# A change to a kernel

A Trainium2 kernel in Tile for eight cores. Each change is traced through the code before it is run; then its result is given, and at the end why.

## The inputs

From the reference program:

~~~python
kernel_name = 'mk_adaln_d1_jaxref_r4_30316a'
~~~

The reference program's inputs, by name, type and shape, before any split over the cores:

~~~text
L0_attn_u: bfloat16 [4, 1024, 256]
L0_attn_Wq: bfloat16 [256, 256]
L0_attn_bq: bfloat16 [256]
L0_attn_Wk: bfloat16 [256, 256]
L0_attn_bk: bfloat16 [256]
L0_attn_Wv: bfloat16 [256, 256]
L0_attn_bv: bfloat16 [256]
L0_attn_ssm_k_kernel: bfloat16 [256, 512]
L0_attn_ssm_k_D: bfloat16 [256]
L0_attn_ssm_kernel: bfloat16 [32, 512]
L0_attn_D: bfloat16 [32]
L0_attn_Wo: bfloat16 [256, 256]
L0_attn_bo: bfloat16 [256]
L0_ffn_Wr: bfloat16 [256, 8]
L0_ffn_W1: bfloat16 [8, 256, 1024]
L0_ffn_W2: bfloat16 [8, 1024, 256]
L0_c: bfloat16 [4, 256]
L0_wmod: bfloat16 [256, 1536]
~~~

## The kernel

This version passes the check below.

~~~python
import concourse.bass as bass
from concourse import mybir
BF = mybir.dt.bfloat16
F32 = mybir.dt.float32
AF = mybir.ActivationFunctionType
ALU = mybir.AluOpType
AX = mybir.AxisListType
SYNC = mybir.DependencyInfo(mybir.DependencyClass.Sync, mybir.DependencyReason.DATA)
GROUP = [list(range(8))]
CAP = 96
NE = 8
def input_shard_spec():
    al = ("core_a", "core_b", "hbm")
    ab = ("core_a", "core_b")
    return {
        "L0_attn_u": (ab, "hbm", None),
        "L0_c": (ab, None),
        "L0_attn_ssm_k_kernel": (al, None),
        "L0_attn_ssm_k_D": (al,),
        "L0_attn_ssm_kernel": (al, None),
        "L0_attn_D": (al,),
        "L0_attn_bv": (al,),
        "L0_attn_bq": (al,),
    }
def kernel(tc, ins, outs):
    nc = tc.nc
    mm = nc.tensor.matmul
    def after(later, earlier):
        tc.add_manual_dep(later.ins, earlier.ins.name, SYNC, reason="DMA pacing")
    with tc.manual_schedule(engines={mybir.EngineType.PE}), tc.sbuf_pool(name="sb", bufs=1) as sb, tc.psum_pool(name="ps", bufs=4) as pp:
        atc = tc.sbuf_pool(name="at", bufs=1)
        at = atc.__enter__()
        wac = tc.sbuf_pool(name="wa", bufs=2)
        wa = wac.__enter__()
        def bank(tag="A", dt=F32):
            return pp.tile([128, 512 if dt == F32 else 1024], dt, tag="bank" + tag, name="bank" + tag,
                           bufs={"A": 4, "B": 2, "C": 2}[tag])
        kp = at.tile([36, 768], BF, name="kp")
        dd = at.tile([36, 1], BF, name="dd")
        mk = at.tile([36, 512], BF, name="mk")
        x = sb.tile([128, 4, 256], BF, name="x")
        nc.vector.memset(kp[:], 0.0)
        wz = sb.tile([128, 512], BF, name="wz")
        nc.vector.memset(wz[:], 0.0)
        nc.sync.dma_start(out=x[:], in_=ins["L0_attn_u"][0].rearrange("(k p) d -> p k d", p=128))
        nc.scalar.dma_start(out=mk[0:32], in_=ins["L0_attn_ssm_k_kernel"][:, :])
        nc.sync.dma_start(out=dd[0:32], in_=ins["L0_attn_ssm_k_D"][:, None])
        cT = sb.tile([128, 2], BF, name="cT")
        wmod = at.tile([128, 2, 1536], BF, name="wmod")
        wmv = ins["L0_wmod"][:, :].rearrange("(k p) f -> p k f", p=128)
        wn = {}
        for n in ("Wk", "Wv", "Wq", "Wo"):
            wn[n] = at.tile([128, 2, 256], BF, name="n" + n)
        def load_w(n):
            return nc.scalar.dma_start(out=wn[n][:], in_=ins["L0_attn_" + n][:, :].rearrange("(k p) d -> p k d", p=128))
        nc.sync.dma_start(out=cT[:], in_=ins["L0_c"][0].rearrange("(k p) -> p k", p=128))
        load_w("Wk")
        nc.scalar.preload_act_table_set("natural_log_exp_and_others")
        nc.sync.dma_start(out=mk[32:36], in_=ins["L0_attn_ssm_kernel"][:, :])
        nc.scalar.dma_start(out=wmod[:, :, 0:512], in_=wmv[:, :, 0:512])
        nc.sync.dma_start(out=dd[32:36], in_=ins["L0_attn_D"][:, None])
        bia = sb.tile([128, 4, 256], BF, name="bia")
        wr = sb.tile([128, 2, 8], BF, name="wr")
        def load_b(j, n):
            src = ins["L0_attn_" + n]
            nc.scalar.dma_start(out=bia[:, j, :], in_=src[None, :].broadcast_to([128, 256]))
        load_b(0, "bk")
        load_w("Wv")
        load_w("Wq")
        bvq = sb.tile([128, 2, 32], BF, name="bvq")
        nc.scalar.dma_start(out=bvq[:, 0, :], in_=ins["L0_attn_bv"][None, :].broadcast_to([128, 32]))
        nc.scalar.dma_start(out=bvq[:, 1, :], in_=ins["L0_attn_bq"][None, :].broadcast_to([128, 32]))
        def warm(n):
            b_ = bank("B")
            for _ in range(n):
                mm(b_[:], wz[:, 0:128], wz[:], start=True, stop=True)
        kpd = nc.dram_tensor("kpd", [36, 768], BF)
        nc.vector.tensor_copy(kp[0:32, 127:639], mk[0:32])
        nc.vector.tensor_tensor(kp[0:32, 127:128], mk[0:32, 0:1], dd[0:32], op=ALU.add)
        nc.sync.dma_start(out=kpd[0:32, :], in_=kp[0:32])
        nc.scalar.copy(kp[32:36, 128:640], mk[32:36, ::-1])
        nc.gpsimd.tensor_tensor(kp[32:36, 639:640], mk[32:36, 0:1], dd[32:36], op=ALU.add)
        nc.sync.dma_start(out=kpd[32:36, :], in_=kp[32:36])
        T1 = at.tile([128, 32, 640], BF, name="T1")
        T2 = at.tile([128, 4, 640], BF, name="T2")
        kpt = kpd[:, :].tensor
        chain = []
        def paced(out, in_, depth=3):
            i_ = nc.sync.dma_start(out=out, in_=in_)
            if len(chain) >= depth:
                after(i_, chain[-depth])
            chain.append(i_)
            return i_
        def toep(dst, row, n):
            return paced(dst, bass.AP(tensor=kpt, offset=row * 768, ap=[[1, 128], [768, n], [1, 640]]))
        for i in range(4):
            toep(T1[:, 2 * i:2 * i + 2, :], 2 * i, 2)
        toep(T2[:, 0:2], 32, 2)
        toep(T2[:, 2:4], 34, 2)
        for i in range(4, 8):
            toep(T1[:, 2 * i:2 * i + 2, :], 2 * i, 2)
        for i in range(8, 16):
            toep(T1[:, 2 * i:2 * i + 2, :], 2 * i, 2)
        paced(wmod[:, :, 512:1024], wmv[:, :, 512:1024])
        paced(wmod[:, :, 1024:1536], wmv[:, :, 1024:1536])
        paced(wn["Wo"][:], ins["L0_attn_Wo"][:, :].rearrange("(k p) d -> p k d", p=128))
        W1 = sb.tile([128, NE, 2, 1024], BF, name="W1")
        W2 = sb.tile([128, NE, 8, 256], BF, name="W2")
        for e in range(NE):
            paced(W1[:, e], ins["L0_ffn_W1"][e].rearrange("(k p) f -> p k f", p=128), 2)
            paced(W2[:, e], ins["L0_ffn_W2"][e].rearrange("(k p) f -> p k f", p=128), 2)
        IJ = sb.tile([128, 256], BF, name="IJ")
        ones = sb.tile([128, 128], BF, name="ones")
        tri = sb.tile([128, 128], BF, name="tri")
        eps = sb.tile([128, 1], F32, name="eps")
        nc.gpsimd.memset(IJ[:], 0.0)
        nc.gpsimd.affine_select(out=IJ[:, 0:128], in_=IJ[:, 0:128], compare_op=ALU.not_equal, fill=1.0,
                                base=0, pattern=[[-1, 128]], channel_multiplier=1)
        nc.gpsimd.affine_select(out=IJ[:, 128:256], in_=IJ[:, 128:256], compare_op=ALU.not_equal, fill=1.0,
                                base=-127, pattern=[[1, 128]], channel_multiplier=1)
        nc.gpsimd.dma_start(out=bia[:, 3, :], in_=ins["L0_attn_bo"][None, :].broadcast_to([128, 256]))
        nc.gpsimd.dma_start(out=wr[:], in_=ins["L0_ffn_Wr"][:, :].rearrange("(k p) e -> p k e", p=128))
        nc.vector.memset(ones[:], 1.0)
        nc.vector.memset(eps[:], 1e-5)
        nc.gpsimd.affine_select(out=tri[:], in_=ones[:], compare_op=ALU.is_gt, fill=0.0,
                                base=0, pattern=[[1, 128]], channel_multiplier=-1)
        iof = sb.tile([128, CAP], F32, name="iof")
        io = sb.tile([128, CAP], BF, name="io")
        nc.gpsimd.iota(iof[:], pattern=[[1, CAP]], base=0, channel_multiplier=0, allow_small_or_imprecise_dtypes=True)
        nc.gpsimd.tensor_copy(io[:], iof[:])
        tie = sb.tile([128, 2, 8], F32, name="tie")
        nc.gpsimd.iota(tie[:], pattern=[[0, 2], [1, 8]], base=0, channel_multiplier=0, allow_small_or_imprecise_dtypes=True)
        nc.gpsimd.tensor_scalar(tie[:], tie[:], -(2.0 ** -16), None, op0=ALU.mult)
        th = sb.tile([128, 2], F32, name="th")
        sil = sb.tile([128, 2], F32, name="sil")
        nc.vector.tensor_scalar(th[:], cT[:], -1.0, 80.0, op0=ALU.mult, op1=ALU.min)
        nc.scalar.activation(th[:], th[:], AF.Exp)
        nc.vector.tensor_scalar(th[:], th[:], 1.0, None, op0=ALU.add)
        nc.vector.reciprocal(th[:], th[:])
        nc.vector.tensor_tensor(sil[:], cT[:], th[:], op=ALU.mult)
        s3 = sb.tile([128, 3, 2], BF, name="s3")
        nc.vector.tensor_copy(s3[:, 0], sil[:])
        modc = sb.tile([128, 8], F32, name="modc")
        def mod_cols(j0, dst):
            ps_ = bank("B")
            for i in range(4):
                j, h = j0 + i // 2, i % 2
                for k in range(2):
                    mm(ps_[:, i:i + 1], wmod[:, k, j * 256 + h * 128:j * 256 + h * 128 + 128], s3[:, 0, k:k + 1],
                       start=(k == 0), stop=(k == 1))
            nc.vector.tensor_copy(modc[:, dst:dst + 2], ps_[:, 0:2])
            nc.vector.tensor_scalar(modc[:, dst + 2:dst + 4], ps_[:, 2:4], 1.0, None, op0=ALU.add)
        WT = {}
        def transpose_w(dst, blocks):
            pt = bank("B", BF)
            for i, blk in enumerate(blocks):
                nc.tensor.transpose(pt[:, i * 128:i * 128 + 128], blk, IJ[:, 0:128])
            nc.scalar.copy(dst[:], pt[:, 0:512].rearrange("p (a b) -> p a b", a=2))
        warm(7)
        for n in ("Wk", "Wv", "Wq"):
            WT[n] = at.tile([128, 2, 256], BF, name="T" + n)
            transpose_w(WT[n], [wn[n][:, eh, dh * 128:dh * 128 + 128] for dh in range(2) for eh in range(2)])
            if n == "Wk":
                warm(3)
        mod_cols(0, 0)
        def layernorm(src, dst, nm, ks):
            st = sb.tile([128, 4, 6], F32, name="st" + nm)
            mv = sb.tile([128, 4, 2], F32, name="mv" + nm)
            rs = sb.tile([128, 4], F32, name="rs" + nm)
            for k in ks:
                nc.vector.bn_stats(st[:, k, :], src[:, k, :])
                nc.vector.bn_aggr(mv[:, k, :], st[:, k, :])
            a, b = ks[0], ks[-1] + 1
            nc.scalar.activation(rs[:, a:b], mv[:, a:b, 1], AF.Ln, bias=eps[:])
            nc.scalar.activation(rs[:, a:b], rs[:, a:b], AF.Exp, scale=-0.5)
            for k in ks:
                nc.vector.tensor_scalar(dst[:, k, :], src[:, k, :], mv[:, k, 0:1], rs[:, k:k + 1],
                                        op0=ALU.subtract, op1=ALU.mult)
        z1 = at.tile([128, 4, 256], BF, name="z1")
        hT = at.tile([128, 2, 4, 2, 128], BF, name="hT")
        layernorm(x, z1, "1a", (0, 1))
        layernorm(x, z1, "1b", (2, 3))
        for kp_ in range(2):
            for dh in range(2):
                b_ = bank()
                for k2 in range(2):
                    k = kp_ * 2 + k2
                    mm(b_[:, k2 * 256:k2 * 256 + 256], z1[:, k, dh * 128:dh * 128 + 128], IJ[:], start=True, stop=True)
                o = hT[:, dh, 2 * kp_:2 * kp_ + 2]
                i_ = b_[:].rearrange("p (a b c) -> p a b c", a=2, b=2)
                if dh:
                    nc.vector.tensor_scalar(o, i_, modc[:, 2 + dh:3 + dh], modc[:, dh:dh + 1], op0=ALU.mult, op1=ALU.add)
                else:
                    nc.scalar.activation(o, i_, AF.Identity, scale=modc[:, 2 + dh:3 + dh], bias=modc[:, dh:dh + 1])
        ks_ = at.tile([128, 8, 4, 32], BF, name="ks")
        vs_ = at.tile([128, 8, 4, 64], BF, name="vs")
        kr = at.tile([128, 8, 4, 32], BF, name="kr")
        vr = at.tile([128, 8, 4, 64], BF, name="vr")
        def a2a(o, i, pat="R P S F -> S P R F", stream=None):
            with tc.collective(replica_groups=GROUP, shared_outs=[o], sems=1, stream=stream) as cc:
                (r,) = cc.sems
                inc = cc.remote_dma_broadcast_einops(o, i, remote_sem=r, rearrange=pat)
                cc.wait_inc(r, inc, acquire=[o])
        for j, (n, v) in enumerate((("Wk", 1), ("Wv", 0), ("Wq", 1))):
            for kp_ in range(2):
                b_ = bank()
                for k2 in range(2):
                    k = kp_ * 2 + k2
                    o = b_[:, k2 * 256:k2 * 256 + 256]
                    for dh in range(2):
                        mm(o, hT[:, dh, k, v, :], WT[n][:, dh, :], start=(dh == 0), stop=(dh == 1))
                if j == 0:
                    for k2 in range(2):
                        nc.vector.tensor_tensor(ks_[:, :, 2 * kp_ + k2, :],
                                                b_[:, k2 * 256:k2 * 256 + 256].rearrange("p (s c) -> p s c", s=8),
                                                bia[:, j, :].rearrange("p (s c) -> p s c", s=8), op=ALU.add)
                else:
                    eng = nc.scalar.copy if kp_ == 0 else nc.vector.tensor_copy
                    eng(vs_[:, :, 2 * kp_:2 * kp_ + 2, 32 * (j - 1):32 * j].rearrange("p s k c -> p k s c"),
                        b_[:].rearrange("p (k s c) -> p k s c", k=2, s=8))
            if j == 0:
                a2a(kr[:].rearrange("p s k c -> p s (k c)"), ks_[:].rearrange("p s k c -> p s (k c)"), stream="k")
        a2a(vr[:].rearrange("p s k c -> p s (k c)"), vs_[:].rearrange("p s k c -> p s (k c)"))
        kv_ = kr[:].rearrange("p (b h) k c -> p b (h k) c", b=4)
        vv_ = vr[:].rearrange("p (b h) k c -> p b (h k) c", b=4)
        v2 = at.tile([128, 32, 4, 8], BF, name="v2")
        q2 = at.tile([128, 2, 32, 4, 2, 2], BF, name="q2")
        k2 = at.tile([128, 32, 32], BF, name="k2")
        kvt = at.tile([128, 4, 8, 8, 32], BF, name="kvt")
        y2 = sb.tile([128, 2, 8, 2, 4, 8], BF, name="y2")
        yr = sb.tile([128, 2, 2, 8, 32], BF, name="yr")
        def kconv(hh):
            b_ = bank("C")
            bv = b_[:, 0:256].rearrange("p (c b i) -> p c b i", c=8, b=4)
            for cc_ in range(8):
                c = hh * 8 + cc_
                for d in range(5):
                    mm(bv[:, cc_, :, d:8], T1[:, c, 128 * d:128 * d + 128], kv_[:, :, 0:8 - d, c],
                       start=(d == 0), stop=(d == 4))
            nc.scalar.copy(k2[:, hh * 8:hh * 8 + 8, :], b_[:, 0:256].rearrange("p (c b) -> p c b", c=8))
            hs = slice(hh * 8, hh * 8 + 8)
            nc.vector.tensor_tensor(v2[:, hs].rearrange("p c b i -> p (b i) c"),
                                    vv_[:, :, :, hs].rearrange("p b i c -> p (b i) c"),
                                    bvq[:, 0, None, hs].broadcast_to([128, 32, 8]), op=ALU.add)
            for p in range(2):
                nc.gpsimd.tensor_tensor(q2[:, p, hs].rearrange("p c b h k -> p (b h) k c"),
                                        vr[:, :, 2 * p:2 * p + 2, 32 + hh * 8:40 + hh * 8],
                                        bvq[:, None, None, 1, hs].broadcast_to([128, 8, 2, 8]), op=ALU.add)
            nc.vector.tensor_tensor(kvt[:, hh], k2[:, hh * 8:hh * 8 + 8, None, :].broadcast_to([128, 8, 8, 32]),
                                    v2[:, None, hh * 8:hh * 8 + 8].rearrange("p o c b i -> p o c (b i)").broadcast_to([128, 8, 8, 32]),
                                    op=ALU.mult)
        PARTS = {0: [(0, [0, 1, 4, 5]), (1, [1]), (1, [4, 5]), (2, [4, 5]), (3, [4, 5]), (4, [4, 5])],
                 1: [(0, [2, 3, 6, 7]), (1, [2, 3, 6, 7]), (2, [2, 3, 6, 7]), (3, [3]), (3, [6, 7]), (4, [6, 7])]}
        def conv(hh, p):
            yb = wa.tile([128, 8, 8, 16], BF, tag="yb", name="yb")
            kvv = kvt[:, hh].rearrange("p a c (b i) -> p (a c b) i", b=4)
            kv4 = kvt[:, hh].rearrange("p a c (b h k) -> p (a c b) h k", b=4, h=2)
            for n in range(2):
                b_ = bank()
                bv = b_[:].rearrange("p (m h k) -> p m h k", h=2, k=2)
                rows = slice(n * 128, n * 128 + 128)
                mms = PARTS[p]
                for ii, (d, blks) in enumerate(mms):
                    l_ = T2[:, hh, 128 * (4 - d):128 * (4 - d) + 128]
                    h0, k0 = blks[0] // 4, blks[0] % 4 % 2
                    if len(blks) == 4:
                        o = bv
                        r_ = kv4[:, rows, :, blks[0] - d:blks[0] - d + 2]
                    elif len(blks) == 2:
                        o = bv[:, :, h0, :]
                        r_ = kvv[:, rows, blks[0] - d:blks[0] - d + 2]
                    else:
                        o = bv[:, :, h0, k0]
                        r_ = kvv[:, rows, blks[0] - d]
                    mm(o, l_, r_, start=(ii == 0), stop=(ii == len(mms) - 1))
                nc.scalar.copy(yb[:, 4 * n:4 * n + 4], b_[:].rearrange("p (a c i) -> p a c i", a=4, c=8))
                if n == 0:
                    yield
            qb = q2[:, p, hh * 8:hh * 8 + 8].rearrange("p a b h k -> p a (b h k)")[:, :, None, :]
            nc.vector.tensor_tensor(yb[:], yb[:], qb.broadcast_to([128, 8, 8, 16]), op=ALU.mult)
            t4 = wa.tile([128, 4, 8, 16], BF, tag="t4", name="t4")
            nc.vector.tensor_tensor(t4[:], yb[:, 0:4], yb[:, 4:8], op=ALU.add)
            t2 = wa.tile([128, 2, 8, 16], BF, tag="t2", name="t2")
            nc.vector.tensor_tensor(t2[:], t4[:, 0:2], t4[:, 2:4], op=ALU.add)
            nc.vector.tensor_tensor(y2[:, p, :, :, hh, :].rearrange("p s k n -> p n (s k)"), t2[:, 0], t2[:, 1], op=ALU.add)
        def run(g, n=99):
            for _ in range(n):
                if next(g, "end") == "end":
                    return
        def send_y(p):
            a2a(yr[:, p], y2[:, p].rearrange("p s k h n -> p s k (h n)"), "R P S K F -> S P K R F")
        gab = sb.tile([128, 512], F32, name="gab")
        gmx = at.tile([128, 512], F32, name="gmx")
        xb = sb.tile([128, 4, 256], F32, name="xb")
        WoT = sb.tile([128, 2, 256], BF, name="WoT")
        wop = at.tile([128, 2, 32, 8], BF, name="wop")
        rem = sb.tile([128, 2], F32, name="rem")
        sbc = at.tile([128, 6, 128], BF, name="sbc")
        def prep():
            for i in range(1, 3):
                nc.vector.tensor_tensor(sil[:] if i == 2 else rem[:], rem[:] if i == 2 else sil[:], s3[:, i - 1], op=ALU.subtract)
                nc.vector.tensor_copy(s3[:, i], sil[:] if i == 2 else rem[:])
            nc.vector.tensor_copy(sbc[:], s3[:].rearrange("p a b -> p (a b)")[:, :, None].broadcast_to([128, 6, 128]))
            mod_cols(3, 4)
            gps = bank("B")
            for i, j in enumerate((2, 5)):
                for m in range(6):
                    mm(gps[:, i * 256:i * 256 + 256], sbc[:, m, :], wmod[:, m % 2, j * 256:j * 256 + 256],
                       start=(m == 0), stop=(m == 5))
            nc.scalar.activation(gmx[:], gps[:], AF.Abs, scale=2.0)
            nc.vector.tensor_scalar(gab[:], gps[:], 0.0, 0.5, op0=ALU.is_ge, op1=ALU.subtract)
            nc.vector.scalar_tensor_tensor(gab[:], gmx[:], 0.5, gab[:], op0=ALU.max, op1=ALU.mult)
            nc.gpsimd.tensor_copy(wop[:], wn["Wo"][:].rearrange("p e (n h) -> p e h n", n=8))
            nc.gpsimd.tensor_tensor(gmx[:, 0:256], bia[:, 3, :], gab[:, 0:256], op=ALU.mult)
            nc.gpsimd.tensor_tensor(xb[:], x[:], gmx[:, None, 0:256].broadcast_to([128, 4, 256]), op=ALU.add)
            transpose_w(WoT, [wop[:, eh, 16 * g:16 * g + 16, :].rearrange("p h n -> p (h n)") for g in range(2) for eh in range(2)])
        x1 = sb.tile([128, 4, 256], F32, name="x1")
        z2 = sb.tile([128, 4, 256], BF, name="z2")
        yT = sb.tile([128, 2, 2, 2, 128], BF, name="yT")
        h2T = sb.tile([128, 2, 2, 2, 128], BF, name="h2T")
        lg = sb.tile([128, 4, 8], F32, name="lg")
        mx8 = sb.tile([128, 4, 8], F32, name="mx8")
        ex = sb.tile([128, 4, 8], F32, name="ex")
        sm = sb.tile([128, 4], F32, name="sm")
        mask = sb.tile([128, 4, 8], BF, name="mask")
        gate = sb.tile([128, 4, 8], F32, name="gate")
        pos = sb.tile([128, 4, 8], F32, name="pos")
        def middle(p):
            kk = slice(2 * p, 2 * p + 2)
            b_ = bank("B")
            for g in range(2):
                for k2_ in range(2):
                    mm(b_[:, (g * 2 + k2_) * 128:(g * 2 + k2_) * 128 + 128],
                       yr[:, p, k2_, 4 * g:4 * g + 4, :].rearrange("p r c -> p (r c)"), IJ[:, 128:256], start=True, stop=True)
            nc.scalar.copy(yT[:, p], b_[:].rearrange("p (g a b) -> p g a b", g=2, a=2))
            yield
            b_ = bank("B")
            for k2_ in range(2):
                o = b_[:, k2_ * 256:k2_ * 256 + 256]
                for g in range(2):
                    mm(o, yT[:, p, g, k2_, :], WoT[:, g, :], start=(g == 0), stop=(g == 1))
            nc.vector.tensor_tensor(x1[:, kk], b_[:].rearrange("p (a b) -> p a b", a=2),
                                    gab[:, None, 0:256].broadcast_to([128, 2, 256]), op=ALU.mult)
            nc.vector.tensor_tensor(x1[:, kk], x1[:, kk], xb[:, kk], op=ALU.add)
            layernorm(x1, z2, f"2{p}", (2 * p, 2 * p + 1))
            yield
            b_ = bank("B", BF)
            for dh in range(2):
                for k2_ in range(2):
                    nc.tensor.transpose(b_[:, (dh * 2 + k2_) * 128:(dh * 2 + k2_) * 128 + 128],
                                        z2[:, 2 * p + k2_, dh * 128:dh * 128 + 128], IJ[:, 0:128])
            i_ = b_[:, 0:512].rearrange("p (g a b) -> p g a b", g=2, a=2)
            nc.vector.tensor_scalar(h2T[:, p, 0], i_[:, 0], modc[:, 6:7], modc[:, 4:5], op0=ALU.mult, op1=ALU.add)
            nc.scalar.activation(h2T[:, p, 1], i_[:, 1], AF.Identity, scale=modc[:, 7:8], bias=modc[:, 5:6])
            yield
            lps = bank("B")
            for k2_ in range(2):
                for dh in range(2):
                    mm(lps[:, k2_ * 8:k2_ * 8 + 8], h2T[:, p, dh, k2_, :], wr[:, dh, :], start=(dh == 0), stop=(dh == 1))
            sh = [128, 2, 8]
            nc.vector.tensor_tensor(lg[:, kk], lps[:, 0:16].rearrange("p (a b) -> p a b", a=2), tie[:], op=ALU.add)
            for k2_ in range(2):
                nc.vector.max(mx8[:, 2 * p + k2_, :], lg[:, 2 * p + k2_, :])
            nc.vector.tensor_tensor(mask[:, kk], lg[:, kk], mx8[:, kk, 1:2].broadcast_to(sh), op=ALU.is_ge)
            yield
            pps = bank("B")
            mf = mask[:, kk].rearrange("p a b -> p (a b)")
            mm(pps[:, 0:16], tri[:], mf, start=True, stop=False)
            mm(pps[:, 8:16], ones[:], mf[:, 0:8], start=False, stop=True)
            nc.vector.scalar_tensor_tensor(pos[:, kk], pps[:, 0:16].rearrange("p (a b) -> p a b", a=2), 1.0, mask[:, kk],
                                           op0=ALU.add, op1=ALU.mult)
            nc.vector.tensor_scalar(pos[:, kk], pos[:, kk], 1.0, None, op0=ALU.subtract)
            nc.vector.tensor_tensor(ex[:, kk], lg[:, kk], mx8[:, kk, 0:1].broadcast_to(sh), op=ALU.subtract)
            nc.scalar.activation(ex[:, kk], ex[:, kk], AF.Exp)
            nc.vector.tensor_reduce(sm[:, kk], ex[:, kk], axis=AX.X, op=ALU.add)
            nc.vector.reciprocal(sm[:, kk], sm[:, kk])
            nc.vector.tensor_tensor(gate[:, kk], ex[:, kk], mask[:, kk], op=ALU.mult)
            nc.vector.tensor_tensor(gate[:, kk], gate[:, kk], sm[:, kk, None].broadcast_to(sh), op=ALU.mult)
        kconv(0)
        kconv(1)
        run(conv(0, 0))
        kconv(2)
        run(conv(1, 0))
        c_ = conv(0, 1)
        run(c_, 1)
        kconv(3)
        run(conv(2, 0))
        run(conv(3, 0))
        send_y(0)
        m0, m1 = middle(0), middle(1)
        run(c_)
        prep()
        run(conv(1, 1))
        for hh in (2, 3):
            c_ = conv(hh, 1)
            run(c_, 1)
            run(m0, 1)
            run(c_)
            run(m0, 1)
        send_y(1)
        outv = outs[0][:, :, :].flatten().rearrange("(r k p d) -> p r k d", r=8, k=4, p=128)
        P, G, PT, y, xe, ht = {}, {}, {}, {}, {}, {}
        def onehot(p):
            P[p] = mo.tile([128, NE, 2, CAP], BF, name=f"P{p}")
            G[p] = mo.tile([128, NE, 2, CAP], BF, name=f"G{p}")
            PT[p] = mo.tile([128, NE, 256], BF, name=f"PT{p}")
            y[p] = mo.tile([128, NE, 256], BF, name=f"y{p}")
            for e in range(NE):
                for k in range(2):
                    nc.vector.tensor_scalar(P[p][:, e, k, :], io[:], pos[:, 2 * p + k, e:e + 1], None, op0=ALU.is_equal)
            for e in range(NE):
                for k in range(2):
                    nc.gpsimd.tensor_scalar(G[p][:, e, k, :], io[:], pos[:, 2 * p + k, e:e + 1], gate[:, 2 * p + k, e:e + 1],
                                            op0=ALU.is_equal, op1=ALU.mult)
        def gather(p, ep):
            b_ = bank("B")
            bv = b_[:, 0:4 * CAP].rearrange("p (a b c) -> p a b c", a=2, b=2)
            for i in range(2):
                for dh in range(2):
                    for k in range(2):
                        mm(bv[:, dh, i, :], z2[:, 2 * p + k, dh * 128:dh * 128 + 128], P[p][:, 2 * ep + i, k, :],
                           start=(k == 0), stop=(k == 1))
            xe[p, ep] = wk.tile([128, 2, 2, CAP], BF, tag="xe", name="xe")
            for dh in range(2):
                nc.vector.tensor_scalar(xe[p, ep][:, dh], bv[:, dh], modc[:, 6 + dh:7 + dh], modc[:, 4 + dh:5 + dh],
                                        op0=ALU.mult, op1=ALU.add)
        def ffn1(p, e):
            h_ = ht[p, e] = wk.tile([128, 8, CAP], BF, tag="ht", name="ht", bufs=3)
            for fp in range(2):
                b_ = bank()
                bv = b_[:, 0:4 * CAP].rearrange("p (a b) -> p a b", a=4)
                for f2 in range(4):
                    f = 4 * fp + f2
                    for dh in range(2):
                        mm(bv[:, f2, :], W1[:, e, dh, f * 128:f * 128 + 128], xe[p, e // 2][:, dh, e % 2, :],
                           start=(dh == 0), stop=(dh == 1))
                if fp:
                    nc.vector.tensor_scalar(h_[:, 4 * fp:4 * fp + 4, :], bv, 0.0, None, op0=ALU.max)
                else:
                    nc.scalar.activation(h_[:, 4 * fp:4 * fp + 4, :], bv, AF.Relu)
        def ffn2(p, e):
            yp = bank("C")
            for f in range(8):
                mm(yp[0:CAP, 0:256], ht[p, e][:, f, :], W2[:, e, f, :], start=(f == 0), stop=(f == 7))
            nc.vector.tensor_tensor(y[p][0:CAP, e, :], yp[0:CAP, 0:256], gab[0:CAP, 256:512], op=ALU.mult)
        def gate_rows(p, ep):
            pt = bank("B", BF)
            for i in range(2):
                for k in range(2):
                    nc.tensor.transpose(pt[0:CAP, (2 * i + k) * 128:(2 * i + k) * 128 + 128], G[p][:, 2 * ep + i, k, :], IJ[:, 0:128])
            nc.scalar.copy(PT[p][0:CAP, 2 * ep:2 * ep + 2, :], pt[0:CAP, 0:512].rearrange("p (a b) -> p a b", a=2))
        def combine(p, ks):
            n = len(ks)
            ob = mo.tile([128, n, 256], BF, name=f"ob{p}{ks[0]}")
            ev = mo.tile([128, 8, n, 256], BF, name=f"ev{p}{ks[0]}")
            b_ = bank("C")
            for j, k in enumerate(ks):
                for e in range(NE):
                    mm(b_[:, j * 256:j * 256 + 256], PT[p][0:CAP, e, k * 128:k * 128 + 128], y[p][0:CAP, e, :],
                       start=(e == 0), stop=(e == NE - 1))
            b0 = 2 * p + ks[0]
            nc.vector.tensor_tensor(ob[:], b_[:, 0:256 * n].rearrange("p (a b) -> p a b", a=n), x1[:, b0:b0 + n, :], op=ALU.add)
            evf = ev[:].rearrange("p r k d -> p r (k d)")
            with tc.collective(replica_groups=GROUP, shared_outs=[evf], sems=1) as cc:
                (r,) = cc.sems
                inc = cc.remote_dma_broadcast_einops(evf, ob[:].rearrange("p k d -> p (k d)"), remote_sem=r,
                                                     repeat="R p f -> S p R f")
                cc.wait_inc(r, inc, acquire=[evf])
            for j in range(n):
                nc.sync.dma_start(out=outv[:, :, b0 + j, :], in_=ev[:, :, j, :])
        run(m0)
        wac.__exit__(None, None, None)
        atc.__exit__(None, None, None)
        moc = tc.sbuf_pool(name="mo", bufs=1, reuse_waits="tile")
        mo = moc.__enter__()
        wkc = tc.sbuf_pool(name="wk", bufs=2, reuse_waits="tile")
        wk = wkc.__enter__()
        onehot(0)
        gather(0, 0)
        for g in range(2 * NE + 1):
            p, e = g // NE, g % NE
            if g < 2 * NE:
                ffn1(p, e)
                if e % 2 == 0 and (e < 6 or p == 0):
                    gather(*((p, e // 2 + 1) if e < 6 else (1, 0)))
            if g:
                ffn2((g - 1) // NE, (g - 1) % NE)
                if g % 2 == 0:
                    gate_rows((g - 1) // NE, (g - 1) % NE // 2)
            if 1 <= g <= 5:
                run(m1, 1)
                if g == 5:
                    run(m1)
                    onehot(1)
            if g == NE + 1:
                combine(0, [0, 1])
        combine(1, [0])
        combine(1, [1])
        wkc.__exit__(None, None, None)
        moc.__exit__(None, None, None)
~~~

## The check

Each version is built for the chip and then run in the instruction-level simulator with its race detector on. The run must end, and the outputs must be finite and agree with the reference within bounds. A version can fail by a data race, a semaphore race, a deadlock, NaN or inf, wrong values, a read of memory that it has not written, or a refusal by the build. The simulator fills memory that was never written with NaN and refuses most reads of bytes that still belong to an earlier tile. Tile gives a tile its slot at its first write; tiles of one tag take their slots in the order in which the code first writes them, while other ready work may be reordered; a deadlock over slots is found when the kernel is built.

## Change 1, to the kernel above

~~~diff
--- before.py
+++ after.py
@@ -56,9 +56,7 @@
         nc.sync.dma_start(out=cT[:], in_=ins["L0_c"][0].rearrange("(k p) -> p k", p=128))
         load_w("Wk")
         nc.scalar.preload_act_table_set("natural_log_exp_and_others")
-        nc.sync.dma_start(out=mk[32:36], in_=ins["L0_attn_ssm_kernel"][:, :])
         nc.scalar.dma_start(out=wmod[:, :, 0:512], in_=wmv[:, :, 0:512])
-        nc.sync.dma_start(out=dd[32:36], in_=ins["L0_attn_D"][:, None])
         bia = sb.tile([128, 4, 256], BF, name="bia")
         wr = sb.tile([128, 2, 8], BF, name="wr")
         def load_b(j, n):
@@ -78,7 +76,7 @@
         nc.vector.tensor_copy(kp[0:32, 127:639], mk[0:32])
         nc.vector.tensor_tensor(kp[0:32, 127:128], mk[0:32, 0:1], dd[0:32], op=ALU.add)
         nc.sync.dma_start(out=kpd[0:32, :], in_=kp[0:32])
-        nc.scalar.copy(kp[32:36, 128:640], mk[32:36, ::-1])
+        nc.gpsimd.tensor_copy(kp[32:36, 128:640], mk[32:36, ::-1])
         nc.gpsimd.tensor_tensor(kp[32:36, 639:640], mk[32:36, 0:1], dd[32:36], op=ALU.add)
         nc.sync.dma_start(out=kpd[32:36, :], in_=kp[32:36])
         T1 = at.tile([128, 32, 640], BF, name="T1")
@@ -118,6 +116,8 @@
                                 base=0, pattern=[[-1, 128]], channel_multiplier=1)
         nc.gpsimd.affine_select(out=IJ[:, 128:256], in_=IJ[:, 128:256], compare_op=ALU.not_equal, fill=1.0,
                                 base=-127, pattern=[[1, 128]], channel_multiplier=1)
+        nc.gpsimd.dma_start(out=mk[32:36], in_=ins["L0_attn_ssm_kernel"][:, :])
+        nc.gpsimd.dma_start(out=dd[32:36], in_=ins["L0_attn_D"][:, None])
         nc.gpsimd.dma_start(out=bia[:, 3, :], in_=ins["L0_attn_bo"][None, :].broadcast_to([128, 256]))
         nc.gpsimd.dma_start(out=wr[:], in_=ins["L0_ffn_Wr"][:, :].rearrange("(k p) e -> p k e", p=128))
         nc.vector.memset(ones[:], 1.0)
@@ -281,8 +281,9 @@
             t4 = wa.tile([128, 4, 8, 16], BF, tag="t4", name="t4")
             nc.vector.tensor_tensor(t4[:], yb[:, 0:4], yb[:, 4:8], op=ALU.add)
             t2 = wa.tile([128, 2, 8, 16], BF, tag="t2", name="t2")
-            nc.vector.tensor_tensor(t2[:], t4[:, 0:2], t4[:, 2:4], op=ALU.add)
-            nc.vector.tensor_tensor(y2[:, p, :, :, hh, :].rearrange("p s k n -> p n (s k)"), t2[:, 0], t2[:, 1], op=ALU.add)
+            eng = nc.vector if hh == 3 else nc.gpsimd
+            eng.tensor_tensor(t2[:], t4[:, 0:2], t4[:, 2:4], op=ALU.add)
+            eng.tensor_tensor(y2[:, p, :, :, hh, :].rearrange("p s k n -> p n (s k)"), t2[:, 0], t2[:, 1], op=ALU.add)
         def run(g, n=99):
             for _ in range(n):
                 if next(g, "end") == "end":
@@ -298,9 +299,9 @@
         sbc = at.tile([128, 6, 128], BF, name="sbc")
         def prep():
             for i in range(1, 3):
-                nc.vector.tensor_tensor(sil[:] if i == 2 else rem[:], rem[:] if i == 2 else sil[:], s3[:, i - 1], op=ALU.subtract)
-                nc.vector.tensor_copy(s3[:, i], sil[:] if i == 2 else rem[:])
-            nc.vector.tensor_copy(sbc[:], s3[:].rearrange("p a b -> p (a b)")[:, :, None].broadcast_to([128, 6, 128]))
+                nc.gpsimd.tensor_tensor(sil[:] if i == 2 else rem[:], rem[:] if i == 2 else sil[:], s3[:, i - 1], op=ALU.subtract)
+                nc.gpsimd.tensor_copy(s3[:, i], sil[:] if i == 2 else rem[:])
+            nc.gpsimd.tensor_copy(sbc[:], s3[:].rearrange("p a b -> p (a b)")[:, :, None].broadcast_to([128, 6, 128]))
             mod_cols(3, 4)
             gps = bank("B")
             for i, j in enumerate((2, 5)):
@@ -390,13 +391,18 @@
         m0, m1 = middle(0), middle(1)
         run(c_)
         prep()
+        def mid(m):
+            with tc.high_priority():
+                run(m, 1)
         run(conv(1, 1))
-        for hh in (2, 3):
-            c_ = conv(hh, 1)
-            run(c_, 1)
-            run(m0, 1)
-            run(c_)
-            run(m0, 1)
+        c_ = conv(2, 1)
+        run(c_, 1)
+        mid(m0)
+        run(c_)
+        c_ = conv(3, 1)
+        run(c_, 1)
+        mid(m0)
+        run(c_)
         send_y(1)
         outv = outs[0][:, :, :].flatten().rearrange("(r k p d) -> p r k d", r=8, k=4, p=128)
         P, G, PT, y, xe, ht = {}, {}, {}, {}, {}, {}
@@ -468,7 +474,8 @@
                 cc.wait_inc(r, inc, acquire=[evf])
             for j in range(n):
                 nc.sync.dma_start(out=outv[:, :, b0 + j, :], in_=ev[:, :, j, :])
-        run(m0)
+        for _ in range(3):
+            mid(m0)
         wac.__exit__(None, None, None)
         atc.__exit__(None, None, None)
         moc = tc.sbuf_pool(name="mo", bufs=1, reuse_waits="tile")
@@ -481,17 +488,18 @@
             p, e = g // NE, g % NE
             if g < 2 * NE:
                 ffn1(p, e)
-                if e % 2 == 0 and (e < 6 or p == 0):
-                    gather(*((p, e // 2 + 1) if e < 6 else (1, 0)))
+                if e % 2 == 0 and e < 6:
+                    gather(p, e // 2 + 1)
+                elif (p, e) == (0, 7):
+                    gather(1, 0)
             if g:
                 ffn2((g - 1) // NE, (g - 1) % NE)
                 if g % 2 == 0:
                     gate_rows((g - 1) // NE, (g - 1) % NE // 2)
-            if 1 <= g <= 5:
-                run(m1, 1)
-                if g == 5:
-                    run(m1)
-                    onehot(1)
+            if g in (1, 2, 4, 5, 6):
+                mid(m1)
+            if g == 6:
+                onehot(1)
             if g == NE + 1:
                 combine(0, [0, 1])
         combine(1, [0])
~~~

### Trace

1. Hunks in order.
 - Hunk 1 deletes the SP loads of `mk[32:36]` and `dd[32:36]` (SBUF, four partitions each).
 - Hunk 2 moves the reversed copy into `kp[32:36, 128:640]` from `nc.scalar.copy` to `nc.gpsimd.tensor_copy`.
 - Hunk 3 adds GpSimd loads of `mk[32:36]` and `dd[32:36]` after the two `IJ` selects.
 - Hunk 4 moves the last two adds of `conv` (`t2`, `y2`) to GpSimd for `hh` other than 3.
 - Hunk 5 moves the `rem`, `sil`, `s3`, `sbc` steps of `prep` to GpSimd.
 - Hunk 6 adds `mid` with `tc.high_priority()` and moves the second piece of `m0` to before the second half of `conv(3, 1)`.
 - Hunk 7 replaces `run(m0)` by three `mid(m0)`.
 - Hunk 8 moves `gather(1, 0)` to g = 7, the pieces of `m1` to g = 1, 2, 4, 5, 6, and `onehot(1)` to g = 6.

2. Hunk 8, pieces and order. `middle` has four yields, hence five pieces. `m1` is advanced at g = 1, 2, 4, 5, 6, which makes five, so `pos` and `gate` for p = 1 are written by the fifth piece, just before `onehot(1)` in the same trip. `gather(1, 0)` runs at g = 7, where (p, e) = (0, 7), and reads `P[1]`, made at g = 6, and `z2[:, 2:4]`, made by the second piece at g = 2. The order closes.

3. Hunk 8, slots. Could tag `xe` (2 slots) deadlock? The first writes come in the order (0,0), (0,1) at g = 0, (0,2) at g = 2, (0,3) at g = 4, (1,0) at g = 7. The fifth takes the slot of (0,2), whose last readers are `ffn1(0, 4)` and `ffn1(0, 5)`, written at g = 4 and 5. At g = 8, `ffn1(1, 0)` reads (1,0), then `gather(1, 1)` takes the slot of (0,3), last read by `ffn1(0, 7)` at g = 7. At the last, `gather(1, 3)` at g = 12 takes the slot of (1,1), last read at g = 11. No slot waits on a later reader.

4. Hunks 6 and 7. `m0` is advanced twice inside the `conv` sequence and three times afterwards, five in all, so `z2` and `pos` for p = 0 precede `onehot(0)` and `gather(0, 0)`. Its first piece reads `yr[:, 0]`, which `send_y(0)` delivers earlier in the text. The second piece reads `WoT`, `gab` and `xb`, all written by `prep()` earlier. `conv(3, 1)` is run to its end before `send_y(1)`, so `y2[:, 1]` has all four `hh` written. Bank tag B has two slots and each piece consumes its bank within itself, with the consuming read on Vector or Scalar in that same piece. Priority can move ready work, but the tracked data edges still stand.

5. Hunk 4, legality. `t4`, `t2` and `y2` are SBUF tiles, and the Trainium skill's PSUM page bars only PSUM operands from GpSimd; none of these is PSUM. The `y2` writes for `hh` 0 to 2 are on GpSimd and for `hh` 3 on Vector, in disjoint `hh` columns; `send_y` reads all of them and takes tracked waits on both engines. The `t2` to `y2` pair on GpSimd reads the same partitions that each core wrote, so the page's cross-core hazard does not arise.

6. Hunk 5. For i = 1, `rem` = `sil` - `s3[:, 0]`, then `s3[:, 1]` is copied from `rem`; for i = 2, `sil` = `rem` - `s3[:, 1]`, then `s3[:, 2]` from `sil`. This is the same arithmetic on SBUF tiles. The earlier writers of `sil` and `s3[:, 0]` are on Vector and are textually before, so the reads are ordered after them. The product `sbc` is read by matmuls later in the text. This closes.

7. Hunk 2, legality of the copy. The operands are SBUF, bfloat16, start partition 32 on both sides, 512 columns reversed: 128 to 639 in the destination. Column 639 is then overwritten by the next GpSimd instruction on the same partitions. The engine choice raises no fault by itself.

8. Hunks 1 to 3 together: who writes `mk[32:36]` before the copy reads it? The writes of `mk` that remain ahead of it are `nc.scalar.dma_start(out=mk[0:32], ...)`, which covers partitions 0 to 31. `mk` has no memset; the memsets there are of `kp` and `wz`. For `dd` the remaining earlier write is `dd[0:32]`. The readers are `nc.gpsimd.tensor_copy(kp[32:36, 128:640], mk[32:36, ::-1])` and the `tensor_tensor` on `mk[32:36, 0:1], dd[32:36]`, both before `T1` is even declared. The new loads stand after `toep`, all the paced weight loads, the `IJ` memset and both selects.

9. Could the scheduler hoist the new loads in front of the readers? Dependencies are recorded in the order the code writes instructions. When the copy is recorded, partitions 32 to 35 of `mk` have no writer. When the load is recorded, it overlaps an earlier read, so a write-after-read edge makes it wait for the copy and the add. The reordering freedom covers only ready work, so the loads cannot go first. The edge fixes the wrong order on every schedule.

10. Could old contents be harmless? `at` is entered right after `sb` at the start and `mk` has its own tile with `bufs=1`; no line of the kernel fills rows 32 to 35 first. The simulator holds NaN there. The four rows go to `kp[32:36, 128:640]`, then `kpd[32:36, :]`, then `T2` through `toep(T2[:, 0:2], 32, 2)` and `toep(T2[:, 2:4], 34, 2)`, and `T2` is the stationary operand of every `conv` matmul. Nothing reloads `kp` after the late DMA, so the data never reaches the filter.

11. Weighing. The slot, piece and engine changes of hunks 4 to 8 close on their lines. The moved loads do not: the GpSimd copy reads four partitions of `mk`, and the add reads four of `dd`, before any write, on every schedule, and near the start of the run. The forecast is a failure by reading never-written memory, with NaN spreading through `T2` as its consequence.

Verdict before the run: it reads memory that it has not written, or goes out of bounds (chance of passing: 3 in 100).

### Result

The version read memory that it had not written, or went out of bounds.

~~~text
concourse.bass_interp.WorkerFailure: Worker process crashed during simulation: 1 (exit code 1), 2 (exit code 1), 3 (exit code 1), 4 (exit code 1), 5 (exit code 1), 6 (exit code 1), 7 (exit code 1), 8 (exit code 1)
Worker 1 raised RuntimeError: Attempt to read data for sbuf tensor mk_110 (id: 8) accessed memory that's uninitialized
(The other workers' errors are in this exception's `raised`, and on stderr.)
~~~

## Trying a fix

Step 8 found it. The message's `mk_110` is the tile `mk`, whose rows 32 to 35 the GpSimd copy reads before their load; `dd[32:36]` has the same slip. Both loads stay on GpSimd and return to the place of the deleted SP loads, before both readers.

~~~diff
--- before.py
+++ after.py
@@ -57,4 +57,6 @@
         load_w("Wk")
         nc.scalar.preload_act_table_set("natural_log_exp_and_others")
+        nc.gpsimd.dma_start(out=mk[32:36], in_=ins["L0_attn_ssm_kernel"][:, :])
+        nc.gpsimd.dma_start(out=dd[32:36], in_=ins["L0_attn_D"][:, None])
         nc.scalar.dma_start(out=wmod[:, :, 0:512], in_=wmv[:, :, 0:512])
         bia = sb.tile([128, 4, 256], BF, name="bia")
@@ -117,6 +119,4 @@
         nc.gpsimd.affine_select(out=IJ[:, 128:256], in_=IJ[:, 128:256], compare_op=ALU.not_equal, fill=1.0,
                                 base=-127, pattern=[[1, 128]], channel_multiplier=1)
-        nc.gpsimd.dma_start(out=mk[32:36], in_=ins["L0_attn_ssm_kernel"][:, :])
-        nc.gpsimd.dma_start(out=dd[32:36], in_=ins["L0_attn_D"][:, None])
         nc.gpsimd.dma_start(out=bia[:, 3, :], in_=ins["L0_attn_bo"][None, :].broadcast_to([128, 256]))
         nc.gpsimd.dma_start(out=wr[:], in_=ins["L0_ffn_Wr"][:, :].rearrange("(k p) e -> p k e", p=128))
~~~

Written before the copy and the add, both loads become tracked writers that their readers wait for, and `kp`, `kpd` and `T2` receive real rows. No tile or byte is added. The early stop may have hidden a fault in the GpSimd steps of `conv` and `prep`; the build already finished and the slot orders close, so a pass is likely. Chance of passing: 90 in 100.

The patched version passed the check.

The run confirms that both loads, placed ahead of their readers, let the whole kernel pass; the patched version was not run on a chip. The patch cures the fault and keeps the loads on GpSimd. It gives up only their late place behind the `IJ` selects. The lines directly before `nc.gpsimd.tensor_copy(kp[32:36, 128:640], mk[32:36, ::-1])` would serve as well. No run moved the `dd` load alone.

## Why change 1 failed

Tile takes dependencies from the order in which accesses are traced, so a reader waits only for a writer traced before it. In the first kernel the SP loads, placed before the scalar copy and the GpSimd add, protected both reads.

A chip would be harmed (not run): rows 32 to 35 of `kp` would be built from leftover SBUF bytes, go through `kpd` into `T2`, and the true taps would never reach `conv`.

The trace in hindsight. The forecast was right. Step 8 decided it, and step 9 closed the way out by reordering; both hold. Step 5 credits the cross-core hazard to the PSUM page, but the Trainium skill states it on its page "GPSIMD Engine Reference". The recount holds: five pieces of `middle`, `m1` advanced at g = 1, 2, 4, 5, 6, two `xe` slots whose earlier readers always come first, 512 reversed columns 128 to 639. The spread of NaN through `T2` in steps 10 and 11 was not run, since the simulator stopped at the read. The patched version keeps the changes of steps 2 to 7 and passes, which settles those doubts for the simulator.

To carry over. When a load is moved to another queue or further down a Tile kernel, find the first read of those exact partitions in trace order and check that the load still stands above it. Tile keeps a late load behind that read rather than hoisting it.
